# A change to a kernel

A Trainium2 kernel in raw Bass for eight cores. Each change is traced through the code before it is run; then its result is given, and at the end why.

## The inputs

From the reference program:

~~~python
kernel_name = 'mk_recurrent_d1_jaxref_1024_9c03bb'
def setup_inputs(seed: int = 0):
    np.random.seed(seed)
    _w = jnp.asarray
    def _L0_attn_setup():
        import jax, jax.numpy as jnp
        import numpy as np
        EMBED_DIM = 1024
        NUM_HEADS = 16
        HEAD_DIM = EMBED_DIM // NUM_HEADS
        BATCH = 2
        SEQ = 2048
        key = jax.random.key(seed)
        ks = jax.random.split(key, 9)
        f16 = jnp.float16
        def w(k):
            return (jax.random.normal(k, (EMBED_DIM, EMBED_DIM), dtype=jnp.float32) * 0.02).astype(f16)
        def b(k):
            return (jax.random.normal(k, (EMBED_DIM,), dtype=jnp.float32) * 0.02).astype(f16)
        hidden = (jax.random.normal(ks[0], (BATCH, SEQ, EMBED_DIM), dtype=jnp.float32) * 0.5).astype(f16)
        return {'hidden_states': hidden, 'wq': w(ks[1]), 'bq': b(ks[2]), 'wk': w(ks[3]), 'bk': b(ks[4]), 'wv': w(ks[5]), 'bv': b(ks[6]), 'wo': w(ks[7]), 'bo': b(ks[8])}
    _L0_attn_in = _L0_attn_setup()
    def _L0_ffn_setup():
        import jax, jax.numpy as jnp
        import numpy as np
        R = 64
        key = jax.random.key(seed)
        k1, k2, k3 = jax.random.split(key, 3)
        B, S, D_IN, D_OUT = (8, 4096, 1024, 1024)
        x = jax.random.normal(k1, (B, S, D_IN), dtype=jnp.float32)
        weight = jax.random.normal(k2, (D_OUT, D_IN), dtype=jnp.float32) * (1.0 / np.sqrt(D_IN))
        disha = jax.random.normal(k3, (R, D_OUT), dtype=jnp.float32) * 0.01
        return {'x': x, 'weight': weight, 'disha': disha}
    _L0_ffn_in = _L0_ffn_setup()
    _d = {
        "L0_attn_hidden_states": _L0_attn_in["hidden_states"],
        "L0_attn_wq": _L0_attn_in["wq"],
        "L0_attn_bq": _L0_attn_in["bq"],
        "L0_attn_wk": _L0_attn_in["wk"],
        "L0_attn_bk": _L0_attn_in["bk"],
        "L0_attn_wv": _L0_attn_in["wv"],
        "L0_attn_bv": _L0_attn_in["bv"],
        "L0_attn_wo": _L0_attn_in["wo"],
        "L0_attn_bo": _L0_attn_in["bo"],
        "L0_ffn_weight": _L0_ffn_in["weight"],
        "L0_ffn_disha": _L0_ffn_in["disha"],
    }
    _x0 = _d["L0_attn_hidden_states"]
    _d["L0_attn_hidden_states"] = jax.random.normal(jax.random.fold_in(jax.random.key(seed), 1), (8, 2048, 1024), dtype=_x0.dtype)
    del _x0
    return _d
~~~

## The kernel

This version passes the check below. Parts that the changes do not touch are left out, as marked.

~~~python
import numpy as np
import concourse.bass as bass
import concourse.mybir as mybir
from concourse.bass_utils import run_bass_kernel_spmd
from contextlib import ExitStack
F32 = mybir.dt.float32
F16 = mybir.dt.float16
AF = mybir.ActivationFunctionType
ALU = mybir.AluOpType
T, E, H, D = 2048, 1024, 16, 64
NP = 128
NTT = T // NP
ECH = E // NP
NTC = 4
NPAIR = H // 2
QW = 32
NPF = 8
LOG_SET = "natural_log_exp_and_others"
EXP_SET = "exp_and_others"
def fills():
    out = []
    for tc in range(NTC):
        for p in range(NPAIR):
            out += [(tc, p, [(sc, 0, 0)]) for sc in range(4 * tc + 1)]
            out.append((tc, p, [(4 * tc + 1, NP, NP), (4 * tc + 3, 3 * NP, 0)]))
            out.append((tc, p, [(4 * tc + 2, 2 * NP, 2 * NP)]))
    return out
FILLS = fills()
BS = [(f, f + 1) for f in range(0, len(FILLS), 2)]
FIRST = {}
LAST = {}
for _f, (_tc, _p, _units) in enumerate(FILLS):
    FIRST.setdefault((_tc, _p), _f)
    LAST[_tc, _p] = _f
def lowest(f):
    return min(col for _, _, col in FILLS[f][2])
def diagonal(f):
    tc, p, units = FILLS[f]
    cols = [col for sc, off, col in units if sc >= 4 * tc]
    return (min(cols), max(cols) + NP) if cols else None
def kq(tc, *pairs):
    return [(k, tc, p) for p in pairs for k in "KQ"]
GSPLIT = 18
def mix(a, b):
    keyed = [((i + 0.5) / len(a), 0, x) for i, x in enumerate(a)] + [((i + 0.5) / len(b), 1, x) for i, x in enumerate(b)]
    return [x for _, _, x in sorted(keyed, key=lambda y: y[:2])]
def tile_order():
    v = {(c, h): [("V", t, h) for t in range(4 * c, 4 * c + 4)] for c in range(NTC) for h in range(2)}
    g = [("G", t, h) for t in range(NTT) for h in range(2)]
    o = [("O", t, h) for t in range(NTT) for h in range(2)]
    out = v[0, 0] + kq(0, 0)
    out += kq(0, 1, 2) + v[0, 1] + kq(0, 3, 4, 5, 6, 7) + v[1, 0] + kq(1, 0, 1)
    out += kq(1, 2) + mix(kq(1, 3) + v[1, 1] + kq(1, 4, 5, 6, 7), g[0:8]) + v[2, 0] + kq(2, 0, 1)
    out += mix(kq(2, 2, 3) + v[2, 1] + kq(2, 4, 5, 6, 7), g[8:10]) + mix(g[10:GSPLIT] + v[3, 0], []) + kq(3, 0, 1)
    out += mix(kq(3, 2, 3) + v[3, 1] + kq(3, 4), g[GSPLIT:]) + kq(3, 5, 6, 7) + o
    return out
PACE = {0: 20.0, 1: 9.7, 2: 7.6, 3: 5.33}
ADD_BY_POOL = (24, 26, 28)
EARLY = [("V", 2, 0), ("V", 3, 0)]
WINDOW = 4
LANDED = [(0.25, 4.0), (0.33, 4.2), (0.58, 7.2), (0.83, 8.3), (1.33, 9.8), (1.58, 10.6), (2.08, 12.8), (2.33, 13.9), (2.9, 15.7)]
WARM = 12
def chunks(t):
    return ECH + (t[0] == "O" and t[1] >= 12)
class Plan:
    def __init__(self):
        self.tiles = tile_order()
        self.order = {e: [] for e in ("PE", "ACT", "DVE", "POOL", "SP")}
        self.free = dict.fromkeys(self.order, 0.0)
        self.done = {}
# ... lines 71 to 73 left out
        self.before = {}
        self.number = {}
        self.held = [None] * 8
        self.open = []
        self.next_s = self.next_pv = 0
        self.left = list(range(len(self.tiles)))
        self.chunks = 0
        self.quota, due = [], 0.0
        for f, _ in BS:
            self.quota.append(due)
            due += PACE[FILLS[f][0]]
        self.side_work()
        self.walk()
    def job(self, engine, token, us, rank, *after):
        self.waiting[engine].append([rank, len(self.waiting[engine]), token, us, list(after)])
    def side_work(self):
        job = self.job
# ... lines 91 to 107 left out
        for tt in range(NTT):
            if tt >= 12:
                after = kq(3, *range(NPAIR)) + [(k, t, h) for k in "VG" for t in range(12, 16) for h in range(2)]
            elif tt >= 4:
                after = [("ADD", 2 * tt - 8), ("ADD", 2 * tt - 7)]
            else:
                after = [("LNA", 12 + tt)]
            job("SP", ("XR", tt), 0.45, 20, *after)
        for m in range(2 * NTT):
            job("SP", ("STO", m), 0.45, 10, ("ADD", m))
        for tt in range(NTT):
# ... lines 119 to 124 left out
            else:
                job("POOL", ("RSTD", tt), 1.0, 0.5, ("STAT", tt))
            job("DVE", ("LNA", tt), 0.55, -2 if tt < 4 else 19 + tt, ("LNR" if tt < 4 else "RSTD", tt),
                *([("T", tt - 2, 1) if tt - 2 < 4 else ("XT", tt - 2)] if tt >= 2 else []))
            if tt < 4:
                job("ACT", ("EVT", tt, 0), 0.62, 0, ("T", tt, 0))
                job("DVE", ("EVT", tt, 1), 0.45, -1.5, ("T", tt, 1))
        job("ACT", ("SET",), 1.3, 1, ("EVT", 3, 0), ("LNR", 3))
        job("DVE", ("BQ",), 0.2, 0.6, ("CST",), ("LNA", 1))
        job("DVE", ("D2H",), 0.7, 21, ("D2",))
        for i in range(2 * ECH):
            job("DVE", ("WEFF", i), 0.75, 22, ("WL", i), ("D2H",))
        for f in range(len(FILLS)):
            job("ACT", ("E", f), 0.09 + 2 * (512 - lowest(f)) * 0.82e-3, 2 + f * 1e-4, ("S", f),
                *([("PV", f - NPF)] if f >= NPF else [("SET",)]))
            if diagonal(f):
                job("POOL", ("MASK", f), 0.16 + (diagonal(f)[1] - diagonal(f)[0]) * 4.4e-3, f * 1e-4, ("E", f))
        for k in range(32):
            tc, p = k // 8, k % 8
            rank = -1 + k * 1e-3
            job("DVE", ("N1", k), 0.4, rank, ("PV", LAST[tc, p]))
            job("DVE", ("N2", k), 0.8, rank, ("N1", k))
            job("DVE", ("N3", k), 0.7, rank, ("N2", k))
            job("DVE", ("N4", k), 0.72, rank, ("N3", k))
        g_before = []
        for n, t in enumerate(self.tiles):
            kind, i, j = t
            if kind in "KQV":
                if kind in "KQ" and i == 0:
                    job("ACT", ("EV",) + t, 0.66, 1 + n * 1e-3, t, ("BQ",))
                else:
                    job("DVE", ("EV",) + t, 0.75, n * 1e-3, t, *([("BV",)] if kind == "V" else []), *([("LNA", 3)] if kind == "V" and i < 3 and j == 0 else []))
            elif kind == "G":
                job("ACT", ("TH", i, j), 0.64, 1 + n * 1e-3, t, *g_before[-2:-1])
                job("DVE", ("GM", i, j), 0.72, n * 1e-3, ("TH", i, j))
                g_before.append(("GM", i, j))
            else:
                m = 2 * i + j
                if m < 24:
                    job("DVE", ("OM", m), 0.72, n * 1e-3, t, ("BO",), *([("STO", m - 4)] if m >= 4 else [("EV", "Q", 3, 7)]))
                    job("DVE", ("OG", m), 0.72, n * 1e-3, ("OM", m), ("GM", i, j))
                    job("DVE", ("ADD", m), 0.72, n * 1e-3, ("OG", m), ("XR", i))
                else:
                    job("DVE", ("OM", m), 0.72, n * 1e-3, t, ("GM", i, j), ("EV", "Q", 3, 7))
                    if m in ADD_BY_POOL:
                        job("POOL", ("ADD", m), 1.25, 4 + m * 1e-3, ("OM", m), ("XR", i))
                    else:
                        job("DVE", ("ADD", m), 0.72, n * 1e-3, ("OM", m), ("XR", i))
    def ready(self, after):
        t = 0.0
        for a in after:
            if a not in self.done:
                return None
            t = max(t, self.done[a])
        return t
    def pick(self, engine):
        best, first = None, None
        known = []
        for at, w in enumerate(self.waiting[engine]):
            t = self.ready(w[4])
            if t is not None:
# ... lines 186 to 188 left out
        for t, rank, nth, at in known:
            if t <= first + 0.02 and (best is None or (rank, nth) < best[:2]):
                best = (rank, nth, at)
        return (first, best[2]) if best else None
    def tile_needs(self, t, ec):
        kind, i, j = t
        half = ec // 4
        if kind == "V":
            return [("EVT", i, half) if i < 4 else ("XT", i), ("WV", j, half)]
        if kind in "KQ":
            return [("EVT", x, half) if x < 4 else ("XT", x) for x in range(4 * i, 4 * i + 4)] + [("WQK", 8 * i + j)]
        if kind == "G":
            return [("EVT", i, half) if i < 4 else ("XT", i), ("WEFF", 2 * ECH - 1)]
        e = ec - (i >= 12)
        return [("WO",), ("N4", 8 * (i // 4) + e)] if e >= 0 else [("BO",)]
    def pe_choices(self):
        out = []
        now = self.free["PE"]
        def add(rank, what, on, after, slack):
            t = self.ready(after)
            if t is not None:
                out.append((max(now, t + slack), rank, what, on))
        taken = {self.bank[x] for x, _ in self.open}
        n, half = divmod(self.number.get("T", 0), 2)
        if n < 4:
            add(0, "T", (n, half), [("LNA", n), ("CST",)] + ([("EVT", n - 2, half)] if n >= 2 else []), 0.1)
        b = self.next_s
        if b < len(BS):
            after = [("EV", x) + FILLS[f][:2] for f in BS[b] for x in "KQ"]
            early = 0.0
            if b:
                after += [("E", f) for f in BS[b - 1]]
                if all(a in self.done for a in after):
                    early = min(0.225, self.done[after[-1]] - self.done[after[-2]])
            add(1 if self.chunks >= self.quota[b] else 4, "S", b, after, 0.1 - early)
        f = self.next_pv
        if f < len(FILLS):
            tc, p, units = FILLS[f]
            after = [("MASK" if diagonal(f) else "E", f)]
            after += [("EV", "V", sc, p // 4) for sc, _, _ in units]
            if f == FIRST[tc, p] and 8 * tc + p:
                after.append(("N4", 8 * tc + p - 1))
            elif f == 0:
                after += [("EV",) + t for t in EARLY]
            add(2, "PV", f, after, 0.2)
        for n, ec in self.open:
            add(3, "MM", n, self.tile_needs(self.tiles[n], ec), 0.1)
        for place, n in enumerate(self.left[:WINDOW]):
            t = self.tiles[n]
            banks = range(6) if self.next_s == len(BS) else range(2)
            if t in EARLY:
                banks = [6 + EARLY.index(t)]
            for k in banks:
                if k not in taken:
                    after = self.tile_needs(t, 0)
                    if self.held[k] is not None:
                        after.append(self.held[k])
                    if 2 <= k < 6:
                        after.append(("E", len(FILLS) - 1))
                    if t[0] == "G" and t[1] < 13 and t[1] > 0:
                        c = (t[1] - 1) // 4
                        after += [x for x in kq(c, *range(8))] + [(w, t[1] - 1, h) for w in "VG" for h in range(2)]
                    add(3.5 + place * 0.02 + k * 0.002, "NEW", (n, k), after, 0.1)
        return out
    def pe_run(self, start, what, on):
        o = self.order["PE"]
        gap = start - self.free["PE"]
        if o and gap > 0.3 and len(self.bank) < 3:
            o.append(("W", int(gap / 0.24)))
        if what == "T":
            o.append(("T",) + on)
            self.number["T"] = 2 * on[0] + on[1] + 1
            self.free["PE"] = start + 0.23
            self.done[("T",) + on] = start + 0.4
        elif what == "S":
            o.append(("S", on))
            us = 0.11
            for f in BS[on]:
                us += sum(512 - off for _, off, _ in FILLS[f][2]) / 2400
                self.done["S", f] = start + us + 0.15
            self.free["PE"] = start + us + 0.11
            self.next_s += 1
        elif what == "PV":
            o.append(("PV", on))
            _, _, units = FILLS[on]
            us = (sum(512 - off for _, off, _ in units) + (128 if lowest(on) else 256)) / 2400
            self.free["PE"] = start + us
            self.done["PV", on] = start + us + 0.2
            self.next_pv += 1
        else:
            if what == "NEW":
                n, k = on
                self.bank[n] = k
                self.before[n] = self.held[k]
                self.open.append([n, 0])
                self.left.remove(n)
            else:
                n = on
            x = next(x for x in self.open if x[0] == n)
            o.append(("MM", n, x[1]))
            self.free["PE"] = start + 0.2165
            self.chunks += 1
            x[1] += 1
            if x[1] == chunks(self.tiles[n]):
                self.open.remove(x)
                t = self.tiles[n]
                self.done[t] = start + 0.2165 + 0.2
                self.held[self.bank[n]] = {"G": ("GM",) + t[1:], "O": ("OM", 2 * t[1] + t[2])}.get(t[0], ("EV",) + t)
    def walk(self):
        while True:
# ... lines 299 to 307 left out
            if not starts:
                break
            engine = min(starts, key=lambda e: starts[e] if e == "PE" else starts[e][0])
            if engine == "PE":
                c = min((c for c in choices if c[0] <= first + 0.01), key=lambda c: c[1])
                self.pe_run(c[0], c[2], c[3])
                continue
            start, at = starts[engine]
            _, _, token, us, _ = self.waiting[engine].pop(at)
            self.order[engine].append(token)
            if engine == "DVE" and token[0] in ("ADD", "OG", "WEFF"):
                start = self.locked = max(start, self.free["POOL"])
                self.locked += us
            elif engine == "POOL":
                start = max(start, self.locked)
            self.free[engine] = start + us
            if engine == "SP":
                mb = self.sizes[token[0]]
                queued = self.dma_free > start + us
                self.dma_free = max(start + us, self.dma_free) + mb / 0.247
                self.done[token] = self.dma_free + (3.0 if queued else 2.0)
                if token[0] in ("WL", "D2"):
                    self.done[token] += 4.0 if token[0] == "D2" else 1.5
                self.loaded += mb
                if self.loaded < LANDED[-1][0]:
                    self.done[token] = float(np.interp(self.loaded, *zip(*LANDED)))
            else:
                self.done[token] = start + us
        assert not any(self.waiting.values()), {e: w[:3] for e, w in self.waiting.items()}
        assert not self.left and self.next_pv == len(FILLS) and not self.open
def build_program():
    nc = bass.Bass("TRN2", target_bir_lowering=False)
    plan = Plan()
    TILES = plan.tiles
    x_d = nc.dram_tensor("x", [T, E], F16, kind="ExternalInput").ap()
    wqk_d = nc.dram_tensor("wqk", [NPAIR, NP, 2 * ECH * NP], F16, kind="ExternalInput").ap()
    wv_d = nc.dram_tensor("wv", [2, NP, ECH, 512], F16, kind="ExternalInput").ap()
    wo_d = nc.dram_tensor("wo", [NP, ECH, E], F16, kind="ExternalInput").ap()
    wT_d = nc.dram_tensor("wT", [E, E], F32, kind="ExternalInput").ap()
    disha_d = nc.dram_tensor("disha", [64, E], F32, kind="ExternalInput").ap()
    bv_d = nc.dram_tensor("bv", [NP, E], F16, kind="ExternalInput").ap()
    bo_d = nc.dram_tensor("bo", [NP, E], F16, kind="ExternalInput").ap()
    cst_d = nc.dram_tensor("cst", [NP, 2 * NP + 2 * ECH], F16, kind="ExternalInput").ap()
    out_d = nc.dram_tensor("out", [T, E], F32, kind="ExternalOutput").ap()
    base = (nc.sbuf_base + 31) // 32 * 32
    top = nc.sbuf_top
    used = 0
    def at(name, shape, dtype, off=None):
        nonlocal used
        per = int(np.prod(shape[1:])) * mybir.dt.size(dtype)
        if off is None:
            off = used
            used += (per + 31) // 32 * 32
        assert base + off + per <= top, (name, off, per, top - base)
        return nc.alloc_sbuf_tensor_at(name, shape, dtype, offset=base + off)
    KT = at("KT", [NP, ECH, T], F16)
    V = at("V", [NP, NTT, E], F16)
    XG = at("XG", [NP, NTT + 1, ECH, NP], F16)
    o_QA = used
    QA = [at(f"QA{i}", [NP, ECH, 512], F16) for i in range(NTC - 1)]
# ... lines 368 to 375 left out
    PT = at("PT", [NP, NPF, 2, 512], F16)
# ... lines 377 to 381 left out
    R = at("R", [NP, 512], F32)
# ... lines 383 to 402 left out
    def out_buffer(m):
        return xb[m % 4] if m < 24 else xb[4 + m - 24]
    def gate(tt, h):
        if tt < 13:
            return XG[:, tt, 4 * h:4 * h + 4, :].rearrange("p a b -> p (a b)")
        return (xn[0], xn[1], G15)[tt - 13][:, h * 512:(h + 1) * 512]
    def residual(tt):
        return XG[:, tt + 1, :, :].rearrange("p a b -> p (a b)") if tt >= 12 else xin[tt % 4][:]
    def keys(tc, ec):
        return XG[:, 4 * tc + 1:4 * tc + 5, ec, :]
    def nth(engine, kind):
        return {t[1:]: i + 1 for i, t in enumerate(x for x in plan.order[engine] if x[0] == kind)}
# ... lines 415 to 422 left out
    last_use = max(v for (k, i, j), v in n_tile.items() if k in "KQ" and i == 3 or k in "VG" and i >= 12)
# ... lines 424 to 427 left out
    with ExitStack() as ctx:
        e = ctx.enter_context
        PSS = e(nc.psum_tensor("PSS", [NP, 4, 512], F32))
        PSO = e(nc.psum_tensor("PSO", [NP, 512], F32))
        PSR = e(nc.psum_tensor("PSR", [NP, 512], F32))
        PSF = e(nc.psum_tensor("PSF", [NP, 2, 512], F32))
        sem = lambda n: e(nc.semaphore(n))
# ... lines 435 to 449 left out
        s_s, s_exp, s_mask, s_pv = sem("s_s"), sem("s_exp"), sem("s_mask"), sem("s_pv")
# ... lines 451 to 455 left out
        def ps(n):
            b = plan.bank[n]
            return PSF[:, b, :] if b < 2 else PSS[:, b - 2, :] if b < 6 else (PSO, PSR)[b - 6][:]
        psT = [PSS.ap().bitcast(F16)[:, i, 0:512] for i in range(4)]
        def tri(blocks):
            return bass.AP(cst.ap().tensor, cst.ap().offset + NP, [list(cst.ap().ap[0]), [0, 2], [0, blocks], [1, NP]])
        @block.sync
        def sync_program(sp):
            for t in plan.order["SP"]:
# ... lines 465 to 476 left out
                elif t[0] == "WQK":
                    c = t[1]
                    if c >= 3:
                        sp.wait_ge(s_tile, max(n_tile[k, (c - 3) // 8, (c - 3) % 8] for k in "KQ"))
                    sp.dma_start(out=wqk[c % 3][:], in_=wqk_d[c % 8].rearrange(
                        "p (a e o) -> p a e o", a=2, e=ECH)).then_inc(s_wqk[c % 3], 16)
                elif t[0] == "D2":
                    sp.wait_ge(s_tile, n_tile["K", 0, 2])
# ... lines 485 to 491 left out
                        sp.wait_ge(s_tile, n_tile["Q", 0, 2])
# ... lines 493 to 497 left out
                elif t[0] == "WO":
                    sp.wait_ge(s_tile, max(n_tile["G", NTT - 1, h] for h in range(2)))
                    sp.dma_start(out=wo[:], in_=wo_d).then_inc(s_wo, 16)
                elif t[0] == "BO":
                    sp.wait_ge(s_ev["V"], 2 * NTT)
                    sp.dma_start(out=bob[:], in_=bo_d).then_inc(s_bo, 16)
                elif t[0] == "XR":
# ... lines 505 to 511 left out
                    else:
                        sp.wait_ge(s_addv, max(n_add[2 * (tt - 4) + h] for h in range(2)))
                    sp.dma_start(out=xin[tt % 4][:], in_=x_d[tt * NP:(tt + 1) * NP, :]).then_inc(s_x[tt % 4], 16)
                elif t[0] == "STO":
# ... lines 516 to 527 left out
        def tensor_program(pe):
            seen = {}
            def fresh(name, v):
                if seen.get(name, 0) >= v:
                    return False
                seen[name] = v
                return True
            def bank_free(who):
                t = plan.before[who]
                if t is None:
                    return
                if t[0] == "GM":
                    if fresh("gm", n_gm[t[1:]]):
                        pe.wait_ge(s_gm, n_gm[t[1:]])
                elif t[0] == "OM":
                    if fresh("om", n_om[t[1:]]):
                        pe.wait_ge(s_om, n_om[t[1:]])
                else:
                    evicted(*t[1:])
            def evicted(kind, i, j):
                if (kind, i, j) in n_eva:
                    if fresh("eva", n_eva[kind, i, j]):
                        pe.wait_ge(s_eva, n_eva[kind, i, j])
                elif fresh("ev" + kind, n_ev[kind][i, j]):
                    pe.wait_ge(s_ev[kind], n_ev[kind][i, j])
            def tokens(tt, half):
                if tt < 4:
                    if fresh(("evt", half), tt + 1):
                        pe.wait_ge(s_evt[half], tt + 1)
                elif fresh(("xt", tt % 4), 16 * (tt // 4)):
                    pe.wait_ge(s_xt[tt % 4], 16 * (tt // 4))
# ... lines 559 to 565 left out
            for t in plan.order["PE"]:
# ... lines 567 to 578 left out
                elif t[0] == "MM":
                    _, n, ec = t
                    kind, i, j = TILES[n]
                    if ec == 0:
                        bank_free(n)
                        if 2 <= plan.bank[n] < 6 and fresh("exp", len(FILLS)):
                            pe.wait_ge(s_exp, len(FILLS))
                        if kind in "KQ":
                            c = 8 * i + j
# ... lines 588 to 596 left out
                    if ec % 4 == 0 and kind in "VG":
                        tokens(i, ec // 4)
                    if ec % 4 == 0 and kind in "KQ":
                        for tt in range(4 * i, 4 * i + 4):
                            tokens(tt, ec // 4)
                    if kind == "V" and ec % 4 == 0 and fresh(("wv", j, ec), 16):
                        pe.wait_ge(s_wv[j][ec // 4], 16)
                    if kind == "O" and e >= 0 and fresh("nrm", 8 * (i // 4) + e + 1):
                        pe.wait_ge(s_nrm, 8 * (i // 4) + e + 1)
                    if kind == "V":
# ... lines 607 to 611 left out
                    elif kind == "G":
                        l, r = XG[:, i + 1, ec, :], Weff[:, ec, j * 512:(j + 1) * 512]
                    elif e < 0:
                        l, r = part[:], bob[:, j * 512:(j + 1) * 512]
                    else:
                        l, r = QA[i // 4][:, e, i % 4 * NP:(i % 4 + 1) * NP], wo[:, e, j * 512:(j + 1) * 512]
                    for q in range(4):
                        ins = pe.matmul(ps(n)[QW * q:QW * q + QW, :], l[:, QW * q:QW * q + QW], r, start=ec == 0, stop=ec == chunks(TILES[n]) - 1)
                    if ec == chunks(TILES[n]) - 1:
                        ins.then_inc(s_tile, 1)
                elif t[0] == "S":
                    for i, f in enumerate(BS[t[1]]):
                        tc, p, units = FILLS[f]
                        if f == FIRST[tc, p]:
                            evicted("K", tc, p)
                            evicted("Q", tc, p)
                        if f >= 2 and fresh("exp", f - 1):
                            pe.wait_ge(s_exp, f - 1)
                        for sc, off, col in units:
                            for h in range(2):
                                ins = pe.matmul(PSS[:, 2 * i + h, col:col + 512 - off],
                                                KT[64 * h:64 * h + 64, p, sc * NP:(sc + 1) * NP],
                                                QA[tc][64 * h:64 * h + 64, p, off:512], start=True, stop=True)
                        ins.then_inc(s_s, 1)
                elif t[0] == "PV":
                    f = t[1]
                    tc, p, units = FILLS[f]
                    k = 8 * tc + p
                    head, tail = f == FIRST[tc, p], f == LAST[tc, p]
                    if f == 0:
                        for tile in EARLY:
                            evicted(*tile)
                    if head and k > 0 and fresh("nrm", k):
                        pe.wait_ge(s_nrm, k)
                    if diagonal(f):
                        if fresh("mask", n_mask[f,]):
                            pe.wait_ge(s_mask, n_mask[f,])
                    elif fresh("exp", f + 1):
                        pe.wait_ge(s_exp, f + 1)
                    for sc, off, col in units:
                        evicted("V", sc, p // 4)
                        for q in range(4):
                            c = p * NP + D * (q % 2) + QW * (q // 2)
                            pe.matmul(PSO[QW * q:QW * q + QW, off:512], V[:, sc, c:c + QW],
                                      PT[:, f % NPF, q % 2, col:col + 512 - off], start=head, stop=tail)
                    for sc, off, col in units:
                        for q in range(4):
                            tiles = [t for t in ((0, 3), (1, 2))[q // 2] if t >= off // NP]
                            if tiles:
                                a = PT[:, f % NPF, q % 2, :].rearrange("p (t c) -> p t c", c=NP)
                                lo, hi = (t + (col - off) // NP for t in (tiles[0], tiles[-1]))
                                ins = pe.matmul(PSR[QW * q:QW * q + QW, 256 - NP * len(tiles):256], ones[:],
                                                a[:, lo:hi + 1:max(1, hi - lo), :], start=head, stop=tail)
                    ins.then_inc(s_pv, 1)
        @block.vector
        def vector_program(dve):
            for t in plan.order["DVE"]:
                if t[0] == "SA":
                    tt = t[1]
                    dve.wait_ge(s_x[tt % 4], 16 * (tt // 4 + 1))
                    if tt >= 2:
                        dve.wait_ge(s_mv, tt - 1)
                    dve.bn_stats(st6[tt % 2][:, 0:6], xin[tt % 4][:, 0:512]).then_inc(s_st, 1)
                elif t[0] == "STAT":
                    tt = t[1]
# ... lines 677 to 685 left out
                elif t[0] == "LNA":
# ... lines 687 to 696 left out
                    dve.tensor_scalar(xn[tt % 2][:], xin[tt % 4][:], mv[tt % 2][:, 0:1], rstd[tt % 2][:],
                                      ALU.subtract, ALU.mult).then_inc(s_xn, 1)
                elif t[0] == "BQ":
                    dve.wait_ge(s_con, 16)
                    dve.tensor_copy(bqk[:], bqk16).then_inc(s_bqk, 1)
                elif t[0] == "D2H":
                    dve.wait_ge(s_d2, 32)
                    dve.tensor_scalar(D2[:], D2[:], 0.5, None, ALU.mult).then_inc(s_d2h, 1)
                elif t[0] == "WEFF":
                    i, ec, h = t[1], t[1] // 2, t[1] % 2
# ... lines 707 to 709 left out
                    dve.wait_ge(s_wt[h], 16 * (ec + 1))
                    dve.scalar_tensor_tensor(Weff[:, ec, c], wbuf[h][:], 0.5, D2[:, c], ALU.mult, ALU.add).then_inc(s_weff, 1)
                elif t[0] == "EV":
                    _, kind, i, j = t
# ... lines 714 to 717 left out
                    if kind == "V":
                        c = slice(j * 512, (j + 1) * 512)
                        dve.tensor_tensor(V[:, i, c], ps(n), bvb[:, c], ALU.add).then_inc(s_ev["V"], 1)
                    elif kind == "K":
                        dve.tensor_scalar(KT[:, j, i * 512:(i + 1) * 512], ps(n), bqk[:, j:j + 1], None,
                                          ALU.add).then_inc(s_ev["K"], 1)
                    else:
                        if i == 2 and j == 0:
                            dve.wait_ge(s_weff, 2 * ECH)
                        dve.tensor_scalar(QA[i][:, j, :], ps(n), bqk[:, 8 + j:9 + j], None, ALU.add).then_inc(s_ev["Q"], 1)
                elif t[0] == "GM":
                    _, tt, h = t
# ... lines 730 to 733 left out
                    dve.scalar_tensor_tensor(gate(tt, h), th[by_th.index((tt, h)) % 2][:], 1.0, ps(n),
                                             ALU.add, ALU.mult).then_inc(s_gm, 1)
                elif t[0] == "OM":
                    m = t[1]
# ... lines 738 to 744 left out
                    if m < 24:
                        if m == 0:
                            dve.wait_ge(s_bo, 16)
                        dve.tensor_tensor(out_buffer(m)[:], ps(n), bob[:, h * 512:(h + 1) * 512], ALU.add).then_inc(s_om, 1)
                    else:
                        dve.tensor_tensor(out_buffer(m)[:], ps(n), gate(tt, h), ALU.mult).then_inc(s_om, 1)
                elif t[0] == "OG":
                    m = t[1]
                    dve.wait_ge(s_om, n_om[m,])
                    dve.wait_ge(s_gm, n_gm[m // 2, m % 2])
                    dve.tensor_tensor(out_buffer(m)[:], out_buffer(m)[:], gate(m // 2, m % 2), ALU.mult).then_inc(s_og, 1)
                elif t[0] == "ADD":
                    m = t[1]
# ... lines 758 to 764 left out
                    else:
                        dve.wait_ge(s_xl[tt - 12], 16)
                    dve.tensor_tensor(out_buffer(m)[:], out_buffer(m)[:], residual(tt)[:, h * 512:(h + 1) * 512], ALU.add).then_inc(s_addv, 1)
                elif t[0] == "N1":
                    k = t[1]
                    dve.wait_ge(s_pv, LAST[k // 8, k % 8] + 1)
                    if k > 0:
                        dve.wait_ge(s_n2, k)
# ... lines 773 to 784 left out
                elif t[0] == "N3":
# ... lines 786 to 790 left out
                    wide = bass.AP(wide.tensor, wide.offset, [list(wide.ap[0]), [1, 16], [0, QW]])
                    dve.transpose(R[:].rearrange("p (j c) -> p j c", c=QW), wide).then_inc(s_n3, 1)
                elif t[0] == "N4":
                    k = t[1]
                    dve.wait_ge(s_n3, k + 1)
                    dve.tensor_tensor(QA[k // 8][:, k % 8, :], PSO[:], R[:], ALU.mult).then_inc(s_nrm, 1)
        @block.scalar
        def scalar_program(act):
            act.preload_act_table_set(LOG_SET)
            act.wait_ge(s_cst, 1)
            for t in plan.order["ACT"]:
                if t[0] == "LNR":
                    tt = t[1]
                    act.wait_ge(s_mv, tt + 1)
                    if tt >= 2:
                        act.wait_ge(s_xn, tt - 1)
                    act.activation(lnv[tt % 2][:], mv[tt % 2][:, 1:2], AF.Ln, bias=epsc[:]).then_inc(s_ln, 1)
                    act.wait_ge(s_ln, tt + 1)
                    act.activation(rstd[tt % 2][:], lnv[tt % 2][:], AF.Exp, scale=-0.5).then_inc(s_rstd, 1)
                elif t[0] == "SET":
                    act.preload_act_table_set(EXP_SET)
                elif t[0] == "EVT":
                    tt = t[1]
                    act.wait_ge(s_t, 2 * tt + 1)
                    act.activation(XG[:, tt + 1, 0:4, :].rearrange("p a b -> p (a b)"), psT[2 * (tt % 2)], AF.Copy).then_inc(s_evt[0], 1)
                elif t[0] == "E":
                    f = t[1]
                    c = slice(lowest(f), 512)
                    act.wait_ge(s_s, f + 1)
                    if f >= NPF:
                        act.wait_ge(s_pv, f - NPF + 1)
                    act.activation(PT[:, f % NPF, :, c], PSS[:, f % 2 * 2:f % 2 * 2 + 2, c], AF.Exp, bias=-2.0, scale=0.125).then_inc(s_exp, 1)
                elif t[0] == "EV":
                    _, kind, i, j = t
                    n = TILES.index((kind, i, j))
                    if n_eva[kind, i, j] == 1:
                        act.wait_ge(s_bqk, 1)
                    act.wait_ge(s_tile, n_tile[TILES[n]])
                    o = KT[:, j, 0:512] if kind == "K" else QA[0][:, j, :]
                    b = j if kind == "K" else 8 + j
                    act.activation(o, ps(n), AF.Identity, bias=bqk[:, b:b + 1]).then_inc(s_eva, 1)
                elif t[0] == "TH":
                    _, tt, h = t
                    n = TILES.index(("G", tt, h))
                    i = by_th.index((tt, h))
                    act.wait_ge(s_tile, n_tile["G", tt, h])
                    if i >= 2:
                        act.wait_ge(s_gm, i - 1)
                    act.activation(th[i % 2][:], ps(n), AF.Tanh).then_inc(s_th, 1)
        @block.gpsimd
        def gpsimd_program(pool):
            pool.memset(epsc[:], 1e-5).then_inc(s_cst, 1)
            pool.memset(half[:], -0.5)
            pool.memset(part[:], 1.0 / NP)
            pool.memset(ones[:], 1.0).then_inc(s_cst, 1)
            pool.wait_ge(s_cst, 2)
            pool.wait_ge(s_con, 16)
            for t in plan.order["POOL"]:
                if t[0] == "RSTD":
                    tt = t[1]
                    pool.wait_ge(s_mv, tt + 1)
                    pool.wait_ge(s_xn, tt - 1)
                    pool.tensor_tensor(lnv[tt % 2][:], mv[tt % 2][:, 1:2], epsc[:], ALU.add).then_inc(s_ve, 1)
                    pool.wait_ge(s_ve, tt - 3)
                    pool.tensor_tensor(rstd[tt % 2][:], lnv[tt % 2][:], half[:], ALU.pow).then_inc(s_rstdp, 1)
                elif t[0] == "MASK":
                    f = t[1]
                    lo, hi = diagonal(f)
                    pool.wait_ge(s_exp, f + 1)
                    a = PT[:, f % NPF, :, lo:hi].rearrange("p h (b c) -> p h b c", c=NP)
                    pool.tensor_tensor(a, a, tri((hi - lo) // NP), ALU.mult).then_inc(s_mask, 1)
                elif t[0] == "ADD":
                    m = t[1]
                    tt, h = m // 2, m % 2
                    pool.wait_ge(s_om, n_om[m,])
                    pool.wait_ge(s_xl[tt - 12], 16)
                    pool.tensor_tensor(out_buffer(m)[:], out_buffer(m)[:], residual(tt)[:, h * 512:(h + 1) * 512],
                                       ALU.add).then_inc(s_addp, 1)
    return nc
def make_inputs(inputs):
    f16 = np.float16
    x = np.asarray(inputs["L0_attn_hidden_states"])
    wq = np.asarray(inputs["L0_attn_wq"])
# ... lines 874 to 882 left out
    def by_pair(a):
        return a.reshape(NPAIR, NP, ECH, NP).transpose(0, 3, 2, 1)
    def by_row(a):
        return np.ascontiguousarray(a.reshape(E, ECH, NP).transpose(2, 1, 0))
# ... lines 887 to 898 left out
def kernel(**inputs):
    in_maps = make_inputs(inputs)
    nc = build_program()
    res = run_bass_kernel_spmd(nc, in_maps, core_ids=list(range(8)))
    return np.stack([res.results[b]["out"] for b in range(8)], axis=0)
~~~

## The check

Each version is built for the chip and then run in the instruction-level simulator with its race detector on. The run must end, and the outputs must be finite and agree with the reference within bounds. A version can fail by a data race, a semaphore race, a deadlock, NaN or inf, wrong values, a read of memory that it has not written, or a refusal by the build. The simulator fills memory that was never written with NaN and refuses most reads of bytes that still belong to an earlier tile.

## Change 1, to the kernel above

~~~diff
--- before.py
+++ after.py
@@ -21,23 +21,39 @@
     out = []
     for tc in range(NTC):
         for p in range(NPAIR):
-            out += [(tc, p, [(sc, 0, 0)]) for sc in range(4 * tc + 1)]
-            out.append((tc, p, [(4 * tc + 1, NP, NP), (4 * tc + 3, 3 * NP, 0)]))
-            out.append((tc, p, [(4 * tc + 2, 2 * NP, 2 * NP)]))
+            out += [(tc, [(p, sc, 0, 0)]) for sc in range(4 * tc + 1)]
+            out.append((tc, [(p, 4 * tc + 1, NP, NP), (p, 4 * tc + 3, 3 * NP, 0)]))
+            if p % 2 == 0:
+                out.append((tc, [(p, 4 * tc + 2, 2 * NP, 2 * NP), (p + 1, 4 * tc + 2, 2 * NP, 0)]))
     return out
 FILLS = fills()
 BS = [(f, f + 1) for f in range(0, len(FILLS), 2)]
+def pieces():
+    out, left = [], None
+    for f, (tc, units) in enumerate(FILLS):
+        p = units[0][0]
+        out.append((f, tc, p, [u for u in units if u[0] == p]))
+        if left:
+            out.append(left)
+            left = None
+        if units[-1][0] != p:
+            left = (f, tc, p + 1, units[1:])
+    return out
+PIECES = pieces()
 FIRST = {}
 LAST = {}
-for _f, (_tc, _p, _units) in enumerate(FILLS):
-    FIRST.setdefault((_tc, _p), _f)
-    LAST[_tc, _p] = _f
+FREED = {}
+for _n, (_f, _tc, _p, _) in enumerate(PIECES):
+    FIRST.setdefault((_tc, _p), _n)
+    LAST[_tc, _p] = _n
+    FREED[_f] = _n
+for _f in range(1, len(FILLS)):
+    FREED[_f] = max(FREED[_f], FREED[_f - 1])
 def lowest(f):
-    return min(col for _, _, col in FILLS[f][2])
+    return min(col for _, _, _, col in FILLS[f][1])
 def diagonal(f):
-    tc, p, units = FILLS[f]
-    cols = [col for sc, off, col in units if sc >= 4 * tc]
-    return (min(cols), max(cols) + NP) if cols else None
+    tc, units = FILLS[f]
+    return sorted(col // NP for _, sc, _, col in units if sc >= 4 * tc)
 def kq(tc, *pairs):
     return [(k, tc, p) for p in pairs for k in "KQ"]
 GSPLIT = 18
@@ -54,7 +70,7 @@
     out += mix(kq(2, 2, 3) + v[2, 1] + kq(2, 4, 5, 6, 7), g[8:10]) + mix(g[10:GSPLIT] + v[3, 0], []) + kq(3, 0, 1)
     out += mix(kq(3, 2, 3) + v[3, 1] + kq(3, 4), g[GSPLIT:]) + kq(3, 5, 6, 7) + o
     return out
-PACE = {0: 20.0, 1: 9.7, 2: 7.6, 3: 5.33}
+PACE = {0: 24.0, 1: 10.4, 2: 8.0, 3: 5.5}
 ADD_BY_POOL = (24, 26, 28)
 EARLY = [("V", 2, 0), ("V", 3, 0)]
 WINDOW = 4
@@ -136,9 +152,9 @@
             job("DVE", ("WEFF", i), 0.75, 22, ("WL", i), ("D2H",))
         for f in range(len(FILLS)):
             job("ACT", ("E", f), 0.09 + 2 * (512 - lowest(f)) * 0.82e-3, 2 + f * 1e-4, ("S", f),
-                *([("PV", f - NPF)] if f >= NPF else [("SET",)]))
+                *([("PV", FREED[f - NPF])] if f >= NPF else [("SET",)]))
             if diagonal(f):
-                job("POOL", ("MASK", f), 0.16 + (diagonal(f)[1] - diagonal(f)[0]) * 4.4e-3, f * 1e-4, ("E", f))
+                job("POOL", ("MASK", f), 0.16 + len(diagonal(f)) * 0.56, f * 1e-4, ("E", f))
         for k in range(32):
             tc, p = k // 8, k % 8
             rank = -1 + k * 1e-3
@@ -214,23 +230,23 @@
             add(0, "T", (n, half), [("LNA", n), ("CST",)] + ([("EVT", n - 2, half)] if n >= 2 else []), 0.1)
         b = self.next_s
         if b < len(BS):
-            after = [("EV", x) + FILLS[f][:2] for f in BS[b] for x in "KQ"]
+            after = [("EV", x, FILLS[f][0], u[0]) for f in BS[b] for u in FILLS[f][1] for x in "KQ"]
             early = 0.0
             if b:
                 after += [("E", f) for f in BS[b - 1]]
                 if all(a in self.done for a in after):
                     early = min(0.225, self.done[after[-1]] - self.done[after[-2]])
             add(1 if self.chunks >= self.quota[b] else 4, "S", b, after, 0.1 - early)
-        f = self.next_pv
-        if f < len(FILLS):
-            tc, p, units = FILLS[f]
+        n = self.next_pv
+        if n < len(PIECES):
+            f, tc, p, units = PIECES[n]
             after = [("MASK" if diagonal(f) else "E", f)]
-            after += [("EV", "V", sc, p // 4) for sc, _, _ in units]
-            if f == FIRST[tc, p] and 8 * tc + p:
+            after += [("EV", "V", sc, p // 4) for _, sc, _, _ in units]
+            if n == FIRST[tc, p] and 8 * tc + p:
                 after.append(("N4", 8 * tc + p - 1))
-            elif f == 0:
+            elif n == 0:
                 after += [("EV",) + t for t in EARLY]
-            add(2, "PV", f, after, 0.2)
+            add(2, "PV", n, after, 0.2)
         for n, ec in self.open:
             add(3, "MM", n, self.tile_needs(self.tiles[n], ec), 0.1)
         for place, n in enumerate(self.left[:WINDOW]):
@@ -264,14 +280,14 @@
             o.append(("S", on))
             us = 0.11
             for f in BS[on]:
-                us += sum(512 - off for _, off, _ in FILLS[f][2]) / 2400
+                us += sum(512 - off for _, _, off, _ in FILLS[f][1]) / 2400
                 self.done["S", f] = start + us + 0.15
             self.free["PE"] = start + us + 0.11
             self.next_s += 1
         elif what == "PV":
             o.append(("PV", on))
-            _, _, units = FILLS[on]
-            us = (sum(512 - off for _, off, _ in units) + (128 if lowest(on) else 256)) / 2400
+            wide = sum(512 - off for _, _, off, _ in PIECES[on][3])
+            us = 1.5 * wide / 2400
             self.free["PE"] = start + us
             self.done["PV", on] = start + us + 0.2
             self.next_pv += 1
@@ -334,7 +350,7 @@
             else:
                 self.done[token] = start + us
         assert not any(self.waiting.values()), {e: w[:3] for e, w in self.waiting.items()}
-        assert not self.left and self.next_pv == len(FILLS) and not self.open
+        assert not self.left and self.next_pv == len(PIECES) and not self.open
 def build_program():
     nc = bass.Bass("TRN2", target_bir_lowering=False)
     plan = Plan()
@@ -621,24 +637,23 @@
                         ins.then_inc(s_tile, 1)
                 elif t[0] == "S":
                     for i, f in enumerate(BS[t[1]]):
-                        tc, p, units = FILLS[f]
-                        if f == FIRST[tc, p]:
-                            evicted("K", tc, p)
-                            evicted("Q", tc, p)
+                        tc, units = FILLS[f]
+                        for u in units:
+                            evicted("K", tc, u[0])
+                            evicted("Q", tc, u[0])
                         if f >= 2 and fresh("exp", f - 1):
                             pe.wait_ge(s_exp, f - 1)
-                        for sc, off, col in units:
+                        for p, sc, off, col in units:
                             for h in range(2):
                                 ins = pe.matmul(PSS[:, 2 * i + h, col:col + 512 - off],
                                                 KT[64 * h:64 * h + 64, p, sc * NP:(sc + 1) * NP],
                                                 QA[tc][64 * h:64 * h + 64, p, off:512], start=True, stop=True)
                         ins.then_inc(s_s, 1)
                 elif t[0] == "PV":
-                    f = t[1]
-                    tc, p, units = FILLS[f]
+                    f, tc, p, units = PIECES[t[1]]
                     k = 8 * tc + p
-                    head, tail = f == FIRST[tc, p], f == LAST[tc, p]
-                    if f == 0:
+                    head, tail = t[1] == FIRST[tc, p], t[1] == LAST[tc, p]
+                    if t[1] == 0:
                         for tile in EARLY:
                             evicted(*tile)
                     if head and k > 0 and fresh("nrm", k):
@@ -648,20 +663,21 @@
                             pe.wait_ge(s_mask, n_mask[f,])
                     elif fresh("exp", f + 1):
                         pe.wait_ge(s_exp, f + 1)
-                    for sc, off, col in units:
+                    for _, sc, off, col in units:
                         evicted("V", sc, p // 4)
                         for q in range(4):
                             c = p * NP + D * (q % 2) + QW * (q // 2)
                             pe.matmul(PSO[QW * q:QW * q + QW, off:512], V[:, sc, c:c + QW],
-                                      PT[:, f % NPF, q % 2, col:col + 512 - off], start=head, stop=tail)
-                    for sc, off, col in units:
+                                      PT[:, f % NPF, q % 2, col:col + 512 - off], start=head, stop=tail and sc == units[-1][1])
+                    for _, sc, off, col in units:
                         for q in range(4):
                             tiles = [t for t in ((0, 3), (1, 2))[q // 2] if t >= off // NP]
                             if tiles:
                                 a = PT[:, f % NPF, q % 2, :].rearrange("p (t c) -> p t c", c=NP)
                                 lo, hi = (t + (col - off) // NP for t in (tiles[0], tiles[-1]))
                                 ins = pe.matmul(PSR[QW * q:QW * q + QW, 256 - NP * len(tiles):256], ones[:],
-                                                a[:, lo:hi + 1:max(1, hi - lo), :], start=head, stop=tail)
+                                                a[:, lo:hi + 1:max(1, hi - lo), :], start=head,
+                                                stop=tail and (sc == units[-1][1] or len(tiles) == 2))
                     ins.then_inc(s_pv, 1)
         @block.vector
         def vector_program(dve):
@@ -818,7 +834,7 @@
                     c = slice(lowest(f), 512)
                     act.wait_ge(s_s, f + 1)
                     if f >= NPF:
-                        act.wait_ge(s_pv, f - NPF + 1)
+                        act.wait_ge(s_pv, FREED[f - NPF] + 1)
                     act.activation(PT[:, f % NPF, :, c], PSS[:, f % 2 * 2:f % 2 * 2 + 2, c], AF.Exp, bias=-2.0, scale=0.125).then_inc(s_exp, 1)
                 elif t[0] == "EV":
                     _, kind, i, j = t
@@ -855,10 +871,11 @@
                     pool.tensor_tensor(rstd[tt % 2][:], lnv[tt % 2][:], half[:], ALU.pow).then_inc(s_rstdp, 1)
                 elif t[0] == "MASK":
                     f = t[1]
-                    lo, hi = diagonal(f)
+                    blocks = diagonal(f)
                     pool.wait_ge(s_exp, f + 1)
-                    a = PT[:, f % NPF, :, lo:hi].rearrange("p h (b c) -> p h b c", c=NP)
-                    pool.tensor_tensor(a, a, tri((hi - lo) // NP), ALU.mult).then_inc(s_mask, 1)
+                    a = PT[:, f % NPF, :, :].rearrange("p h (b c) -> p h b c", c=NP)
+                    a = a[:, :, blocks[0]:blocks[-1] + 1:max(1, blocks[-1] - blocks[0]), :]
+                    pool.tensor_tensor(a, a, tri(len(blocks)), ALU.mult).then_inc(s_mask, 1)
                 elif t[0] == "ADD":
                     m = t[1]
                     tt, h = m // 2, m % 2
~~~

### Trace

1. The hunks in diff order.
 - `fills()`: a fill is now `(tc, [(p, sc, off, col)])`; the `4*tc+2` chunks of pairs p and p+1 share one fill.
 - `PIECES`, `FREED`: new; `FIRST`/`LAST` now hold piece numbers.
 - `lowest`, `diagonal`: `diagonal` returns a list of block numbers.
 - `PACE`: plan timing only.
 - E and MASK jobs: E depends on `("PV", FREED[f - NPF])`.
 - `pe_choices`, `pe_run`, final assert: PV goes by piece.
 - PE S branch: waits for K and Q of every unit; writes PSS.
 - PE PV branch: works by piece; `stop` changes on PSO and PSR; s_pv increments per piece.
 - ACT E: waits on s_pv at `FREED[f - NPF] + 1`.
 - Pool MASK: strided block slice of PT; s_mask.

2. Counts. A pair of p values gives 2(4tc+2)+1 = 8tc+5 fills, so each tc gives 32tc+20: 20, 52, 84, 116, in total 272. This is even, so `BS` has 136 full pairs, and no pair crosses a tc because each count is even.

3. `pieces()` by hand, tc=0. Fill 0 is (p0, sc0) and fill 1 is (p0, sc1 and sc3). Fill 2 is shared, and fill 3 is (p1, sc0). Fill 4 is (p1, sc1 and sc3), and fill 5 is (p2, sc0).
 - Piece 0 = fill 0, piece 1 = fill 1, piece 2 = fill 2 for p0, after which `left` is set.
 - Piece 3 = fill 3 for p1, piece 4 = the left part of fill 2 for p1, piece 5 = fill 4.
 - So `FIRST[0,1]`=3 and `LAST[0,1]`=5; `FIRST[0,0]`=0 and `LAST[0,0]`=2.
 Is a left piece ever lost? Each shared fill has an even p, and p+1 always has fills after it, the last being p=7; so `left` is emptied every time. Total pieces: 272+16 = 288.

4. Does each head piece open the whole accumulator? The head is always (sc=0, off=0): PSO columns 0:512, and PSR columns 0:256 in all four quadrants. The left piece comes second, so it does not start a group over half the columns. All pieces of p precede those of p+1 in the list, so the single PSO/PSR pair never holds two sums. The head waits `pe.wait_ge(s_nrm, k)`, which follows N4 of pair k-1.

5. PT slot reuse. With FREED[0]=0 and FREED[1]=1, fill 2 is used by pieces 2 and 4, and the loop overwrites `FREED[_f] = _n` to leave 4. Fill 3 has piece 3, which `max(FREED[_f], FREED[_f - 1])` raises to 4. E(10) takes slot 2 and waits s_pv ≥ 5, which means pieces 0..4 are finished. E(11) waits for 5 also. s_pv rises once per piece by `ins.then_inc(s_pv, 1)`, attached to the piece's last matmul, and the Trainium skill says matmuls start and complete in program order. Hence both readers of a shared slot are done before it is rewritten.

6. `ins` when a unit has no tiles: for the fill with sc1 and sc3, sc3 has off=384; q=0,1 give [3], q=2,3 give none. The last `ins` is q=1 of sc3, which is the last issued matmul, so the increment covers the whole piece.

7. S writes. For a shared fill, unit p goes to columns 256:512 and unit p+1 to 0:256 of banks 2i and 2i+1. `lowest` is min(256, 0)=0, so E reads 0:512, all written. The second `start=True` in the same bank clears bits, not data, by the Trainium skill's PSUM page, and nothing accumulates there. Does it put two row tiles into one bank? h=0 goes only to bank 2i and h=1 only to 2i+1, for both units, so each bank sees one row tile. The bank's previous reader E(f-2) is covered by `pe.wait_ge(s_exp, f - 1)`.

8. Operands of S for p+1: `evicted("K", tc, u[0])` and `evicted("Q", tc, u[0])` run for every unit, so Q and K of p+1 are waited before fill 2. Q of p is overwritten in place by N4, which follows N1's wait `LAST[k // 8, k % 8] + 1`; in order this requires every piece of p, hence every E and S of its fills.

9. MASK. The shared fill has cols 256 and 0, so blocks [0, 2] and the slice 0:3:2; the fill with sc1 and sc3 has cols 128 and 0, so [0, 1] and 0:2:1; a full diagonal chunk has [0], so 0:1:1. `tri(2)` or `tri(1)` matches the shape [128, 2, blocks, 128]. The old code already gave this instruction three free dims with two blocks; only the step grows from 128 to 256 elements, and the operand stays in SBUF with dim 0 as the partitions. For p, queries 256:384 sit at PT column 256; for p+1 they sit at column 0. Both are the diagonal squares, so the triangle falls right.

10. Left piece and the mask wait: piece 4 has f=2 after piece 3 with f=3. `diagonal(2)` is non-empty, so it uses `n_mask[2,]`; `fresh` skips it only if an equal or larger mask count was already awaited, which is sufficient. One MASK instruction handles both blocks before either piece reads.

11. PV arithmetic for the left piece: off=256, col=0. PSO 256:512 takes PT 0:256. For PSR, q=0,1 use tile 3, lo = 3-2 = 1; q=2,3 use tile 2, lo = 0. Destination 128:256 is where tiles 3 and 2 sit in their quadrants. Correct sums.

12. `stop`. Even p ends with one unit, so stop is set as earlier. Odd p ends with sc1 and sc3: PSO stops on sc3 (`sc == units[-1][1]`); PSR q=0,1 write tile 3 twice and stop on the second; q=2,3 have two tiles, one write, and stop by `len(tiles) == 2`. Each quadrant's group closes exactly on its last write. `start=head` is false there, so nothing is cleared.

13. Deadlock. Does any real wait exceed the planned dependencies? S: the plan lists K and Q for all units and E of the previous pair; the code waits on no more. PV: MASK or E, V, N4, EARLY; same. E: FREED; same. A left piece needs E(f+1) only through its predecessor, and E(f+1) needs slot f-7, freed by older pieces. No loop appears. ACT order of E: FREED is monotone and S(b) needs E of the previous pair, so s_exp counts fills in order.

14. EARLY: the check moved to piece 0, the first PV writer of PSO, so banks 6 and 7 are drained first. `banks` in `pe_choices` depends on `len(BS)` and `("E", len(FILLS) - 1)`, both still fill counts. The local `n` in `pe_choices` is reassigned only after the T branch used it.

15. Unseen: `walk`, `pick` and parts of `tensor_program` and `vector_program`, among them the heads of GM, OM and N2. The changed plan alters the interleaving of the side work with the attention; the printed side-work waits on `s_tile`, `s_gm` and `s_om` use counts derived from the plan's own order (`n_tile`, `n_gm`, `n_om`, `nth`), so they follow it. Printed uses of `FILLS`, `FIRST`, `LAST` and `diagonal` are all adapted.

16. Weighing. The riskiest new access is the late read of a shared PT slot by the second pair's piece, out of fill order; `act.wait_ge(s_pv, FREED[f - NPF] + 1)` with the running maximum closes it. No printed line shows a fault. The remaining risk is a hidden order that the new plan disturbs. The forecast is that the version passes.

Verdict before the run: it passes the check (chance of passing: 83 in 100).

### Result

The version passed the check. It also gave the right result on a Trainium2 chip.

## Why change 1 passed

A near version failed with a data race:

~~~text
RaceCondition: Single-core race (core 0)
READ(PT_56) without proper synchronization with prior op WRITE(PT_56) which is Activation instruction #298, but this READ is only synchronized with Activation instructions through #297.
Prior Instruction I-11291 : ACT Activation out=[dt.float16@PT_56_set+4096:[[8192, 128], [1, 1024]]] in=[dt.float32@PSS_set:[[2048, 128], [1, 1024]], -2, 0.125, 0] func=ActivationFunctionType.Exp  update:S[s_exp]++1
[cut]
~~~

From that version to this one:

~~~diff
--- before.py
+++ after.py
@@ -48,4 +48,6 @@
     LAST[_tc, _p] = _n
     FREED[_f] = _n
+for _f in range(1, len(FILLS)):
+    FREED[_f] = max(FREED[_f], FREED[_f - 1])
 def lowest(f):
     return min(col for _, _, _, col in FILLS[f][1])
~~~

It could most easily have broken in the order of the E jobs on ACT. Every reader of PT rests on a bare count, directly or, for a PV of a masked fill, through the mask: `pe.wait_ge(s_exp, f + 1)` and `pool.wait_ge(s_exp, f + 1)` name E(f) only if ACT runs the fills in ascending order.

Without the running maximum, `FREED[2]` is 4 but `FREED[3]` is 3. In the plan, E(11) then depends on PV piece 3 and E(10) on the later piece 4, while S of both fills is issued as one pair. The planner may therefore place E(11) first. A reader of E(10) then meets its count while E(10) has still to run. Such a swap needs an even shared fill, because S of the next pair waits for both E of this one.

The near version's message fits: the ACT Exp write of PT is instruction #298, and the READ is synchronized only through #297, one short. The reader is cut; likely it is a PV matmul or the mask.

`FREED[_f] = max(FREED[_f], FREED[_f - 1])` makes E(f+1) ready no earlier than E(f), and the rank `2 + f * 1e-4` breaks ties. The counting rule and the possible swap come from the code, the missing synchronization from the message.

The trace in hindsight. Step 13 decided it: "FREED is monotone and S(b) needs E of the previous pair, so s_exp counts fills in order." Step 16 misplaces the maximum where it says the line, "with the running maximum", closes the late read of a shared slot: the wait does close it, but it needs no maximum for that. `FREED[_f] = _n` alone already leaves 4 for fill 2, so E(10) waits for 5 without any maximum; the maximum keeps E(10) ahead of E(11). The other counts recheck: 272 fills, 136 pairs, 288 pieces. Steps 13 and 15 leaned on `pick` and `walk`, partly left out. The pass settles, for the simulator, the doubt about the changed interleaving of side work; the run on the chip gave the right result too.

To carry over. When a planner orders jobs by their dependencies and consumers wait on a bare count, check that a change to those dependencies cannot let a later job become ready before an earlier one, even if each job's own buffer wait is sufficient.
